# A change to a kernel

A Trainium2 kernel in raw Bass. Each change is traced through the code before it is run; then its result is given, and at the end why.

## The inputs

From the reference program:

~~~python
kernel_name = 'mk_flamingo_gated_d1_seqx_r2_9d30e7'
~~~

The reference program's inputs, by name, type and shape:

~~~text
x: float32 [4, 1024, 1024]
ctx_512: float32 [4, 1024, 256]
g_xattn: float32 [1]
g_ffn: float32 [1]
L0_xattn_W: float32 [1, 512]
L0_xattn_b: float32 [1]
L0_ffn_wg: float32 [1024, 8]
L0_ffn_W: float32 [8, 1024, 1024]
L0_ffn_b: float32 [8, 1024]
~~~

## The kernel

This version passes the check below. Parts that the changes do not touch are left out, as marked.

~~~python
from contextlib import ExitStack
import numpy as np
import concourse.bass as bass
from concourse import mybir
P = 128
F32 = mybir.dt.float32
F32R = mybir.dt.float32r
BF16 = mybir.dt.bfloat16
U32 = mybir.dt.uint32
I32 = mybir.dt.int32
ALU = mybir.AluOpType
ACT = mybir.ActivationFunctionType
AX = mybir.AxisListType
MIX = 0.6
EPS = 1e-5
def build(nc, x, ctx, g_xattn, g_ffn, mix_w, mix_b, wg, W, bias, out):
    B, S, H = x.shape
    D = ctx.shape[2]
    E = W.shape[0]
    N = B * S
    T = N // P
    K = H // P
    DC = D // P
    TB = S // P
    GR = 4
    NG = T // GR
    assert (K, TB, DC, E) == (8, 8, 2, 8) and T % GR == 0
    ROW = H + 16
    TOK, SQ, TH, MEAN, VAR, LG = H, H + 1, H + 2, H + 3, H + 4, H + 8
    RX = 16
    RTH = 4
    LEAD = 6
    CG = 32
    NCG = P // CG
    Q, NB, QW = 4, 4, H // 4
    RING = 3
    TURN = 2 * RING
    SLOTS = -(-((N + E * (P - 1)) // P + 1) // TURN) * TURN
    TAB = SLOTS + TURN
    HALF = H // 2
    PAIRS = K // 2
    MOST = PAIRS + 1
# ... lines 43 to 55 stand in the diff
            return where.enter_context(nc.sbuf_tensor(name, shape, dt))
        def sem(name):
            return st.enter_context(nc.semaphore(name))
        ident = sb("ident", [P, P])
# ... lines 60 to 73 left out
        si_half = sb("si_half", [P, T])
        raw = sb("raw", [P, 2, 2, 6])
        ln_v = sb("ln_v", [P, T])
        ln_r = sb("ln_r", [P, T])
        ln_a = sb("ln_a", [P, T])
        ln_ma = sb("ln_ma", [P, T])
        ln_b = sb("ln_b", [P, T])
# ... lines 81 to 92 left out
        pos = sb("pos", [P, T], U32)
        cnt = sb("cnt", [P, E], I32)
        n_slots_i = sb("n_slots_i", [P, E], I32)
# ... lines 96 to 102 left out
        base = sb("base", [P, TAB])
        row = sb("row", [P, TAB])
# ... lines 105 to 111 left out
        slot_tab = sb("slot_tab", [P, 4, TAB], I32)
        in_place = sb("in_place", [P, RING], I32)
        n_filled = sb("n_filled", [P, 1], I32)
        beyond = sb("beyond", [P, TAB], I32)
        scal = sb("scal", [P, RING, 8])
        ez = sb("ez", [P, E])
        scatter_row = sb("scatter_row", [P, RING], U32)
        bias_bc = sb("bias_bc", [P, 2, H])
        w_raw = sb("w_raw", [P, WR, NB, QW])
        zone = ExitStack()
        with zone:
            sb("even_weights", [P, 2, K, H], F32, zone)
            xr = sb("xr", [P, RX, ROW], F32, zone)
            th = sb("th", [P, RTH, H], F32, zone)
            ctx_in = sb("ctx_in", [P, 2, GR * D], F32, zone)
            ctx_tr = sb("ctx_tr", [P, GR, DC, P], F32, zone)
            sj = sb("sj", [P, 2, TB, P], F32, zone)
# ... lines 129 to 135 stand in the diff
                                      .rearrange("p (s e) -> p s e", e=E) for j in range(2)]
        end_by_slot = sj[:, 0, :, :].rearrange("p c n -> p (c n)")[:, 0:TAB * E].rearrange("p (s e) -> p s e", e=E)
        wt = sb("wt", [P, 2, 2, K, H], F32R)
        rows = sb("rows", [P, RING, ROW])
        xb = sb("xb", [P, 2, NB, QW])
        xt = sb("xt", [P, RING, 2, K, P], F32R)
        rb = sb("rb", [P, H])
        if zone_end > nc.sbuf_base:
            sb("gap", [P, (zone_end - nc.sbuf_base) // 4])
        pair = [st.enter_context(nc.psum_tensor(f"pair{i}", [P, 2 * HALF], F32)) for i in range(4)]
        xt_ps, out_ps = pair[0:2], pair[0:2]
        cut_a, cut_b = pair[2], pair[3]
        lgt_ps, small = pair[3][:, 0:HALF].rearrange("e (r n) -> e r n", r=GR), pair[3][:, HALF:2 * HALF]
# ... lines 149 to 151 left out
        lgt = bias_bc[:, 1, 0:HALF].rearrange("e (r n) -> e r n", r=GR)
# ... lines 153 to 156 left out
        x_landed = [sem(f"x_landed{s}") for s in range(RX)]
        ctx_landed = [sem(f"ctx_landed{s}") for s in range(2)]
        row_stored = [sem(f"row_stored{s}") for s in range(RX)]
        w_landed = [sem(f"w_landed{s}") for s in range(WR)]
        xb_landed = [sem(f"xb_landed{s}") for s in range(2)]
        rows_landed = [sem(f"rows_landed{s}") for s in range(RING)]
        out_stored = [sem(f"out_stored{s}") for s in range(RING)]
# ... lines 164 to 172 left out
        scales_ready = sem("scales_ready")
        wij_ready = sem("wij_ready")
        zeros_ready = sem("zeros_ready")
        ctx_turned = sem("ctx_turned")
# ... lines 177 to 185 stand in the diff
        th_ready = sem("th_ready")
        lin_ready = sem("lin_ready")
        xc_ready = sem("xc_ready")
        sq_ready = sem("sq_ready")
# ... lines 190 to 207 left out
        var_ready = sem("var_ready")
# ... lines 209 to 211 left out
        mean_part = sem("mean_part")
# ... lines 213 to 215 left out
        base_ready = sem("base_ready")
        summed = sem("summed")
        finished = sem("finished")
        block = st.enter_context(nc.Block())
        def ctx_home(g):
            return pair[0] if g == 1 else pair[2]
        def ctx_turned_home(g):
# ... lines 223 to 228 stand in the diff
            return t % RX
        def tile_of(rows_of, t):
            return rows_of[t // TB, t % TB]
        def group_of(rows_of, g):
# ... lines 233 to 239 left out
        def load_blocks(engine, row0, u):
            for q in (0, 2, 1, 3):
                engine.dma_start(xb[32 * q:32 * (q + 1), u % 2, :, :],
                                 in_blocks(table[bass.ds(row0, P), :], q)).then_inc(xb_landed[u % 2], 16)
        def load_rows(engine, row0, u):
            engine.dma_start(rows[:, u % RING, :], table[bass.ds(row0, P), :]).then_inc(rows_landed[u % RING], 16)
        @block.sync
        def _(sp):
# ... lines 248 to 250 left out
            def load_tile(t):
                sp.dma_start(xr[:, slot_of(t), 0:H], tile_of(x_t, t)).then_inc(x_landed[slot_of(t)], 16)
            def next_context(g):
                sp.wait_ge(ctx_turned, g - 1)
                load_context(g)
# ... lines 256 to 273 stand in the diff
                sp.dma_start(wcol[:, :], mix_w.rearrange("a (c p) -> p (a c)", p=P)).then_inc(wcol_landed, 16)
            sp.dma_start(gates[:, 0:1], g_xattn.unsqueeze(0).to_broadcast([P, 1])).then_inc(gates_landed, 16)
            sp.dma_start(gates[:, 1:2], g_ffn.unsqueeze(0).to_broadcast([P, 1])).then_inc(gates_landed, 16)
            sp.dma_start(gates[:, 2:3], mix_b.unsqueeze(0).to_broadcast([P, 1])).then_inc(gates_landed, 16)
            for t in range(4):
                load_tile(t)
            next_context(2)
            next_context(3)
            sp.wait_ge(zeros_ready, 1)
# ... lines 283 to 306 stand in the diff
                    sp.dma_start(w_raw[32 * q:32 * (q + 1), m % WR, :, :],
                                 in_blocks(W[bass.ds(e, 1), P * m:P * (m + 1), :].rearrange("a o h -> (a o) h"),
                                           q)).then_inc(w_landed[m % WR], 16)
            for m in range(WR):
# ... lines 311 to 314 left out
            for s in range(RX):
                sp.wait_ge(row_stored[s], 16 * (T // RX))
            load_blocks(sp, 0, 0)
            sp.wait_ge(slots_told, 1)
            def row_of(t):
                return sp.value_load(slot_tab[0:1, 2, bass.ds(t, 1)], min_val=0, max_val=E * N - P)
# ... lines 321 to 323 left out
            def load_next(i, n):
                for q in (0, 2, 1, 3):
                    sp.dma_start(w_raw[32 * q:32 * (q + 1), n, :, :],
                                 in_blocks(W_rows[bass.ds(P * i, P), :], q)).then_inc(w_landed[n], 16)
# ... lines 328 to 335 left out
            with sp.Fori(0, SLOTS // 2) as i:
                for r in range(2):
                    t = 2 * i + r
                    work = sp.value_load(slot_tab[0:1, 0, bass.ds(t, 1)], min_val=0, max_val=MOST)
                    with sp.If(work > 0):
                        sp.wait_ge(xb_turned, t + 2)
                        load_blocks(sp, row_of(t + 3), r + 3)
                        with sp.If(work > 1):
                            m = sp.value_load(slot_tab[0:1, 3, bass.ds(t, 1)], min_val=PAIRS, max_val=E * PAIRS - 1)
                            behind_pair(m)
                            place = sp.snap(m % PAIRS)
                            with sp.If(place < 1):
                                e = sp.snap(m // PAIRS)
                                sp.wait_ge(rb_ready, t + 1)
                                sp.dma_start(bias_bc[:, bass.ds(e % 2, 1), :].rearrange("p a h -> p (a h)"),
                                             bias[bass.ds(e, 1), :].to_broadcast([P, H])).then_inc(bias_landed, 16)
                            with sp.Else():
                                sp.nop()
                            with sp.If(work > 2):
                                with sp.Fori(0, MOST - 2) as n:
                                    more = sp.snap(work - n)
                                    with sp.If(more > 2):
# ... lines 358 to 369 left out
        def _(pool):
# ... lines 371 to 375 left out
            def settled(done, value):
                pool.wait_ge(done, value)
                pool.sem_inc(pool_passed, 1)
            nc.gpsimd.memset(wij[:, :, :], 0.0)
            link(nc.gpsimd.memset(wg_sb[:, :, :], 0.0))
            pool.sem_inc(zeros_ready, 1)
            nc.gpsimd.memset(minus_half[:, :], -0.5)
            nc.gpsimd.memset(minus_one[:, :], -1.0)
            nc.gpsimd.memset(xr[:, :, VAR + 1:LG], 0.0)
            link(nc.gpsimd.memset(ident[:, :], 0.0))
            nc.gpsimd.memset(eight_ones[:, :], 1.0)
            link(nc.gpsimd.memset(ones, 1.0))
            pool.sem_inc(ones_ready, 1)
            link(nc.gpsimd.affine_select(out=ident[:, :], in_=ident[:, :], compare_op=ALU.not_equal, fill=1.0,
                                         base=0, pattern=[[-1, P]], channel_multiplier=1))
            nc.gpsimd.tensor_copy(ones_bf[:, :], ones)
# ... lines 392 to 397 stand in the diff
            pool.sem_inc(masks_ready, 1)
            nc.gpsimd.iota(iota_pick[:, :], [[-1, E]], base=E, channel_multiplier=0,
                           allow_small_or_imprecise_dtypes=True)
            nc.gpsimd.iota(ebase[:, :], [[N, E]], base=0, channel_multiplier=0,
                           allow_small_or_imprecise_dtypes=True)
            nc.gpsimd.iota(iota_slot[:, :], [[1, TAB]], base=0, channel_multiplier=0,
                           allow_small_or_imprecise_dtypes=True)
            nc.gpsimd.iota(iota_p[:, :], [[0, 1]], base=0, channel_multiplier=1,
                           allow_small_or_imprecise_dtypes=True)
            link(nc.gpsimd.iota(cum0_f[:, :], [[N // P, E]], base=0, channel_multiplier=0,
# ... lines 408 to 410 left out
            def of_group(g, col):
                s = slot_of(GR * g)
                return xr[:, s:s + GR, col:col + 1].rearrange("p r a -> p (r a)")
# ... lines 414 to 421 stand in the diff
                link(nc.gpsimd.tensor_tensor(ln_ma[:, four], of_group(g, MEAN), ln_a[:, four], ALU.mult))
            def linear(t):
                s = slot_of(t)
                pool.wait_ge(th_ready, t + 1)
                link(nc.gpsimd.tensor_scalar(ln_b[:, t:t + 1], xr[:, s, TH:TH + 1], nc2h[:, 0:1], ln_ma[:, t:t + 1],
                                             ALU.mult, ALU.subtract))
                nc.gpsimd.tensor_scalar(xr[:, s, 0:H], xr[:, s, 0:H], ln_a[:, t:t + 1], ln_b[:, t:t + 1],
                                        ALU.mult, ALU.add).then_inc(lin_ready, 1)
            def store(t):
# ... lines 431 to 437 stand in the diff
                    bounds_check=E * N - 1, oob_is_err=False).then_inc(row_stored[s], 16)
            norm_scalars(0)
            linear(0)
            linear(1)
            for t in range(T):
                g, r = t // GR, t % GR
                if r == 2 and g + 1 < NG:
                    norm_scalars(g + 1)
                if t + 2 < T:
                    linear(t + 2)
                if r == 3 and g > 0:
                    store(GR * (g - 1))
                    store(GR * (g - 1) + 1)
                if r < 2 and g > 1:
# ... lines 452 to 469 stand in the diff
                nc.gpsimd.tensor_tensor(scal[:, k, 6:7], scal[:, k, 5:6], th2[:, 1:2], ALU.mult).then_inc(gate_part, 1)
# ... lines 471 to 476 stand in the diff
                pool.wait_ge(row_stored[s], 16 * (T // RX))
            load_rows(pool, 0, 0)
# ... lines 479 to 486 stand in the diff
                    def rows_behind(t=t, r=r, i=i):
                        row0 = pool.value_load(slot_tab[0:1, 2, bass.ds(t + 2, 1)], min_val=0, max_val=E * N - P)
                        if r:
                            settled(out_stored[r - 1], 16 * i + 16)
                        else:
                            with pool.If(i > 0):
                                settled(out_stored[RING - 1], 16 * i)
# ... lines 494 to 512 stand in the diff
                pool.wait_ge(rows_landed[(s + 2) % RING], 16 * held[s] + (16 if s else 0))
            for k in range(2):
                pool.wait_ge(xb_landed[k], 64 * ((filled + (4 - k)) // 2))
                pool.wait_ge(w_landed[k], 32 * PIECES)
        @block.scalar
        def _(act):
            def settled(done, value):
                act.wait_ge(done, value)
                act.sem_inc(act_passed, 1)
            act.wait_ge(gates_landed, 48)
            nc.scalar.activation(th2[:, :], gates[:, 0:2], ACT.Tanh).then_inc(tanh_ready, 1)
# ... lines 524 to 556 stand in the diff
                    act.wait_ge(routed, t - 1)
                nc.scalar.activation(xc_tr[:, t % 2, :, :].rearrange("p k n -> p (k n)"),
                                     xt_ps[t % 2][:, :], ACT.Copy).then_inc(xc_copied, 1)
            def logits_copy(g):
                act.wait_ge(routed, GR * (g + 1))
                if g:
                    act.wait_ge(by_token, g)
                nc.scalar.activation(lgt, lgt_ps, ACT.Copy).then_inc(lgt_copied, 1)
            for g in range(2):
                context_copy(g)
# ... lines 567 to 572 stand in the diff
                g, r = t // GR, t % GR
                if t + RTH - 1 < T:
# ... lines 575 to 587 stand in the diff
                nc.scalar.activation(
                    wt[:, bass.ds(par, 1), 0, :, P * m:P * (m + 1)].rearrange("p a k o -> p (a k) o"),
                    ps[:, :].rearrange("p (k o) -> p k o", k=K), ACT.Copy).then_inc(w_hi_ready, 1)
            def pair_high(m):
                par = act.snap((m // PAIRS) % 2)
                column = act.snap((m % PAIRS) * (2 * P))
                for n, ps in enumerate((cut_b, cut_a)):
                    act.wait_ge(w_turned, 2 * m + n + 1)
                    nc.scalar.activation(
                        wt[:, bass.ds(par, 1), 0, :, bass.ds(column + P * n, P)].rearrange("p a k o -> p (a k) o"),
                        ps[:, :].rearrange("p (k o) -> p k o", k=K), ACT.Copy).then_inc(w_hi_ready, 1)
            def xt_high(u, k, ps):
# ... lines 600 to 605 stand in the diff
                nc.scalar.activation(ez[:, :], rows[:, at, LG:LG + E].rearrange("p a e -> p (a e)"), ACT.Exp,
                                     scale=scal[:, at, 2:3].rearrange("p a e -> p (a e)"),
                                     accum_out=scal[:, at, 4:5].rearrange("p a e -> p (a e)")).then_inc(esum_ready, 1)
# ... lines 609 to 616 stand in the diff
            for m in range(4):
                cut_high(0, m, 0, (cut_a, pair[1])[m % 2])
            cut_high(0, 4, 0, cut_a)
            cut_high(0, 5, 0, pair[1])
# ... lines 621 to 626 stand in the diff
            act.wait_ge(slots_told, 1)
            with act.Fori(0, SLOTS // 2) as i:
                for r in range(2):
                    t = 2 * i + r
                    work = act.value_load(slot_tab[0:1, 0, bass.ds(t, 1)], min_val=0, max_val=MOST)
                    with act.If(work > 0):
                        settled(summed, t + 1)
                        xt_high(t + 2, act.snap((t + 2) % RING), cut_a)
                        with act.If(work > 1):
                            m = act.value_load(slot_tab[0:1, 3, bass.ds(t, 1)], min_val=PAIRS, max_val=E * PAIRS - 1)
                            pair_high(m)
                            with act.If(work > 2):
                                with act.Fori(0, MOST - 2) as n:
                                    more = act.snap(work - n)
                                    with act.If(more > 2):
                                        pair_high(act.snap(m + n + 1))
                                    with act.Else():
                                        act.nop()
                            with act.Else():
                                act.nop()
                            act.nop()
# ... lines 648 to 653 stand in the diff
                    with act.Else():
                        act.nop()
        @block.vector
        def _(dve):
# ... lines 658 to 668 left out
            def settled(done, value):
                dve.wait_ge(done, value)
                dve.sem_inc(dve_passed, 1)
            dve.wait_ge(wcol_landed, 16)
            dve.wait_ge(zeros_ready, 1)
            nc.vector.tensor_scalar(wij[:, :, 0:2], wcol[:, :].rearrange("p (a c) -> p c a", c=DC), 0.5, None,
                                    ALU.mult).then_inc(wij_ready, 1)
            dve.wait_ge(gates_landed, 48)
            nc.vector.tensor_scalar(quarter_b[:, :], gates[:, 2:3], 0.25, None, ALU.mult).then_inc(wij_ready, 1)
            dve.wait_ge(tanh_ready, 1)
            nc.vector.tensor_scalar(c2[:, :], th2[:, 0:1], MIX / 2, None, ALU.mult)
            nc.vector.tensor_scalar(c_ln[:, :], th2[:, 0:1], 1.0 - MIX, None, ALU.mult)
            nc.vector.tensor_scalar(c2h[:, :], th2[:, 0:1], MIX / 2 / H, None, ALU.mult)
            nc.vector.tensor_scalar(nc2h[:, :], th2[:, 0:1], -MIX / 2 / H, None, ALU.mult).then_inc(scales_ready, 1)
            def stats(t):
                s = slot_of(t)
                dve.wait_ge(x_landed[s], 16 * (t // RX + 1))
                for h in range(2):
                    last = nc.vector.bn_stats(raw[:, t % 2, h, :], xr[:, s, HALF * h:HALF * (h + 1)])
                last.then_inc(raw_ready, 1)
            def moments(t):
                dve.wait_ge(raw_ready, t + 1)
                nc.vector.bn_aggr(xr[:, slot_of(t), MEAN:MEAN + 2],
                                  raw[:, t % 2, :, :].rearrange("p a b -> p (a b)")).then_inc(mv_ready, 1)
            def add_tanh(t):
                s = slot_of(t)
                dve.wait_ge(lin_ready, t + 1)
                nc.vector.scalar_tensor_tensor(out=xr[:, s, 0:H], in0=th[:, t % RTH, :], scalar=c2[:, 0:1],
                                               in1=xr[:, s, 0:H], op0=ALU.mult, op1=ALU.add).then_inc(xc_ready, 1)
            def per_expert(ap):
                return ap.unsqueeze(2).to_broadcast([P, GR, E])
            def choose(g):
                s, lg = slot_of(GR * g), lg_ps
# ... lines 702 to 704 left out
                link(nc.vector.tensor_tensor(pick[:, :, :], pick[:, :, :],
                                             iota_pick[:, :].unsqueeze(1).to_broadcast([P, GR, E]), ALU.mult))
                link(nc.vector.reduce_max(top_pick[:, :], pick[:, :, :], AX.X))
                nc.vector.tensor_tensor(xr[:, s:s + GR, LG:LG + E], lg, per_expert(top[:, :]), ALU.subtract)
                nc.vector.tensor_tensor(onehot[:, g % 2, :, :], pick[:, :, :], per_expert(top_pick[:, :]),
                                        ALU.is_equal).then_inc(hot_ready, 1)
            def position(g):
# ... lines 712 to 715 left out
                nc.vector.tensor_tensor(cum[:, (g + 1) % 2, :], cum[:, g % 2, :], hot_sum[:, :],
                                        ALU.add).then_inc(cum_ready, 1)
                dve.wait_ge(ranked, g + 1)
                link(nc.vector.tensor_tensor(place[:, :, :], rank_ps, hot, ALU.mult))
                with nc.allow_low_precision("whole numbers below 2**15"):
# ... lines 721 to 724 left out
            for t in range(T):
# ... lines 726 to 729 left out
                if t + LEAD < T:
# ... lines 731 to 739 left out
            def cut_low(e, m, par, ps):
                dve.wait_ge(w_hi_ready, K * e + m + 1)
                where = wt[:, bass.ds(par, 1), :, :, P * m:P * (m + 1)]
                nc.vector.tensor_tensor(where[:, :, 1].rearrange("p a k o -> p (a k) o"),
                                        ps[:, :].rearrange("p (k o) -> p k o", k=K),
                                        where[:, :, 0].rearrange("p a k o -> p (a k) o").bitcast(F32),
# ... lines 746 to 749 left out
            def xt_low(u, k, ps):
                dve.wait_ge(xt_hi_ready, u + 1)
                at = bass.ds(k, 1)
                nc.vector.tensor_tensor(xt[:, at, 1, :, :].rearrange("p a k n -> p (a k n)"), ps[:, :],
                                        xt[:, at, 0, :, :].rearrange("p a k n -> p (a k n)").bitcast(F32),
# ... lines 755 to 759 left out
            def pair_low(m, n, ps):
# ... lines 761 to 763 left out
                where = wt[:, bass.ds(par, 1), :, :, bass.ds(column + P * n, P)]
                nc.vector.tensor_tensor(where[:, :, 1].rearrange("p a k o -> p (a k) o"),
                                        ps[:, :].rearrange("p (k o) -> p k o", k=K),
                                        where[:, :, 0].rearrange("p a k o -> p (a k) o").bitcast(F32),
                                        ALU.subtract).then_inc(w_ready, 1)
            def finish(t, par, s):
                settled(base_ready, t + 1)
                at = bass.ds(s, 1)
                nc.vector.tensor_tensor(scatter_row[:, at], rows[:, at, TOK:TOK + 1].rearrange("p a h -> p (a h)")
                                        .bitcast(I32), beyond[:, bass.ds(t, 1)], ALU.max)
                settled(summed, t + 2)
                in_row = rows[:, at, 0:H].rearrange("p a h -> p (a h)")
                nc.vector.scalar_tensor_tensor(out=in_row, in0=out_ps[par][:, :],
                                               scalar=scal[:, at, 7:8].rearrange("p a h -> p (a h)"),
                                               in1=in_row, op0=ALU.mult, op1=ALU.add).then_inc(finished, 1)
            turn_weights(0, 0, cut_a, 0)
            dve.wait_ge(xc_copied, T)
            turn_weights(0, 1, pair[1], 1)
            cut_low(0, 0, 0, cut_a)
            choose(NG - 1)
            cut_low(0, 1, 0, pair[1])
            position(NG - 1)
            dve.sem_inc(finished, 2)
# ... lines 787 to 790 left out
            slots_all = iota_slot[:, :].unsqueeze(2).to_broadcast([P, TAB, E])
            def per_slot(ap):
                return ap.unsqueeze(1).to_broadcast([P, TAB, E])
            link(nc.vector.scalar_tensor_tensor(out=cnt[:, :], in0=tot_ps, scalar=float(P - 1), in1=ebase[:, :],
                                                op0=ALU.add, op1=ALU.subtract))
# ... lines 796 to 798 left out
            link(nc.vector.tensor_tensor_scan(slot_end[:, :], eight_ones[:, :], n_slots[:, :], 0.0, ALU.mult, ALU.add))
# ... lines 800 to 802 left out
            starts = mark(nc.vector.tensor_tensor(start_by_slot, after_start, per_slot(slot_start[:, :]),
                                                  ALU.mult))
            ends = mark(nc.vector.tensor_tensor(end_by_slot, after_start, per_slot(total[:, :]),
                                                ALU.mult))
            after(begun)
            nc.vector.tensor_scalar(slot_tab[:, 1, :], n_begun[:, :], -1.0, None, ALU.add)
            nc.vector.tensor_scalar(not_last[:, :], n_begun[:, :], float(E), None, ALU.is_lt)
            nc.vector.tensor_scalar(base[:, :], n_begun[:, :], float(N), float(-N), ALU.mult, ALU.add)
# ... lines 811 to 815 left out
            link(nc.vector.scalar_tensor_tensor(out=row_f[:, :], in0=nth[:, :], scalar=float(P), in1=base[:, :],
                                                op0=ALU.mult, op1=ALU.add))
            link(nc.vector.scalar_tensor_tensor(out=row[:, :], in0=limit[:, :], scalar=float(-P), in1=row_f[:, :],
                                                op0=ALU.add, op1=ALU.min))
            link(nc.vector.tensor_tensor(row[:, :], row[:, :], base[:, :], ALU.max))
            nc.vector.tensor_copy(slot_tab[:, 2, :], row[:, :])
            nc.vector.tensor_scalar(n_filled[:, :], slot_end[:, E - 1:E], 1.0, None, ALU.mult)
            link(nc.vector.tensor_scalar(used[:, :], iota_slot[:, :], slot_end[:, E - 1:E], None, ALU.is_lt))
            link(nc.vector.tensor_scalar(done[:, :], nth[:, :], float(PAIRS), None, ALU.min))
            nc.vector.scalar_tensor_tensor(out=slot_tab[:, 3, :], in0=n_begun[:, :], scalar=float(PAIRS),
                                           in1=done[:, :], op0=ALU.mult, op1=ALU.add)
            nc.vector.tensor_scalar(to_do[:, 0:TAB - 1], nth[:, 1:TAB], 0.0, float(PAIRS), ALU.is_equal, ALU.mult)
            link(nc.vector.tensor_scalar(kinds[:, :], done[:, :], 1.0, float(PAIRS), ALU.add, ALU.min))
# ... lines 829 to 831 left out
            link(nc.vector.tensor_tensor(to_do[:, :], to_do[:, :], not_last[:, :], ALU.mult))
            link(nc.vector.tensor_scalar(to_do[:, :], to_do[:, :], 1.0, None, ALU.add))
            with nc.allow_low_precision("whole numbers"):
                nc.vector.reduce_sum(in_place[:, :], used[:, :].rearrange("p (a s) -> p s a", s=RING), AX.X)
            nc.vector.tensor_tensor(slot_tab[:, 0, :], to_do[:, :], used[:, :], ALU.mult).then_inc(slots_told, 1)
# ... lines 837 to 849 left out
            nc.vector.tensor_tensor(row_f[:, :], row_f[:, :], row[:, :], ALU.subtract)
            link(nc.vector.tensor_tensor(limit[:, :], limit[:, :], row[:, :], ALU.subtract))
            nc.vector.tensor_scalar(row_f[:, :], row_f[:, :], iota_p[:, 0:1], float(NOBODY), ALU.is_gt, ALU.mult)
            link(nc.vector.tensor_scalar(limit[:, :], limit[:, :], iota_p[:, 0:1], float(NOBODY), ALU.is_le, ALU.mult))
# ... lines 854 to 856 left out
            with dve.Fori(0, SLOTS // 2) as i:
                for r in range(2):
                    t = 2 * i + r
                    work = dve.value_load(slot_tab[0:1, 0, bass.ds(t, 1)], min_val=0, max_val=MOST)
                    with dve.If(work > 0):
                        dve.wait_ge(xt_ready, t + 2)
                        turn_rows(t + 2, i + 1, r, cut_a)
                        home = dve.snap((t + 2) % RING)
                        with dve.If(work > 1):
                            m = dve.value_load(slot_tab[0:1, 3, bass.ds(t, 1)], min_val=PAIRS, max_val=E * PAIRS - 1)
# ... lines 867 to 872 left out
                            settled(w_ready, 2 * m + 2)
                            with dve.If(work > 2):
                                with dve.Fori(0, MOST - 2) as n:
                                    more = dve.snap(work - n)
                                    with dve.If(more > 2):
# ... lines 878 to 882 left out
                                        settled(w_ready, 2 * m1 + 2)
# ... lines 884 to 890 left out
                        finish(t, r, dve.snap(t % RING))
# ... lines 892 to 894 left out
        def _(pe):
            pe.wait_ge(ones_ready, 1)
            for n in range(8):
                nc.tensor.matmul(pair[1][:, 0:P], ones, ones, start=True, stop=True)
            pe.wait_ge(masks_ready, 2)
# ... lines 900 to 906 stand in the diff
                        last = nc.tensor.transpose(ctx_home(g)[:, P * n:P * (n + 1)],
                                                   ctx_in[:, g % 2, P * n:P * (n + 1)], ident[:, :])
                last.then_inc(ctx_turned, 1)
            def sum_context(g):
                pe.wait_ge(ctx_copied, g + 1)
                for d in range(DC):
                    for c in range(GR):
# ... lines 914 to 919 stand in the diff
                    pe.wait_ge(xc_copied, t - 1)
                for k in range(K):
                    last = nc.tensor.transpose(xt_ps[t % 2][:, P * k:P * (k + 1)],
                                               xr[:, slot_of(t), P * k:P * (k + 1)], ident[:, :])
                last.then_inc(xc_turned, 1)
            def route(t):
# ... lines 926 to 929 left out
                for n in range(K // NCG):
                    for j in range(NCG):
                        last = nc.tensor.matmul(lgt_ps[CG * j:CG * (j + 1), r, :], wg_sb[:, NCG * n + j, :],
# ... lines 933 to 942 left out
            def rank(g):
                pe.wait_ge(hot_ready, g + 1)
                pe.wait_ge(cum_ready, g + 1)
                nc.tensor.matmul(rank_ps, ones_bf[:, :],
                                 cum[:, g % 2, :].unsqueeze(1).to_broadcast([P, GR, E]), start=True, stop=False)
                for r in range(GR - 1):
                    nc.tensor.matmul(rank_ps[:, r + 1:GR, :], ones_bf[:, :],
                                     onehot[:, g % 2, r, :].unsqueeze(1).to_broadcast([P, GR - 1 - r, E]),
# ... lines 951 to 953 left out
            for g in range(2):
                turn_context(g)
            pe.wait_ge(wcol_landed, 16)
# ... lines 957 to 964 stand in the diff
                if r == 1 and g > 0:
                    logits_by_token(g - 1)
                if r == 2 and g > 0:
                    rank(g - 1)
                if t:
                    route(t - 1)
                for n in range(2, NG):
                    if ctx_turn_tile(n) == t:
# ... lines 973 to 978 stand in the diff
            pe.wait_ge(cum_ready, NG + 1)
            nc.tensor.matmul(tot_ps, ones_bf[:, :], cum[:, NG % 2, :], start=True, stop=True).then_inc(totalled, 1)
            def multiply(t, r, e, par):
                pe.wait_ge(xt_ready, t + 1)
                pe.wait_ge(finished, t + 1)
                for h in range(2):
                    pe.wait_ge(w_ready, K * e + K // 2 * (h + 1))
                    for k in range(K):
                        for n, (x_part, w_part) in enumerate(((0, 0), (0, 1), (1, 0))):
                            last = nc.tensor.matmul(
                                out_ps[r % 2][:, HALF * h:HALF * (h + 1)], xt[:, r % RING, x_part, k, :],
                                wt[:, bass.ds(par, 1), w_part, k, HALF * h:HALF * (h + 1)]
# ... lines 991 to 993 left out
            pe.sem_inc(summed, 1)
            pe.wait_ge(slots_told, 1)
            with pe.Fori(0, SLOTS // TURN) as i:
                for r in range(TURN):
                    t = TURN * i + r
                    work = pe.value_load(slot_tab[0:1, 0, bass.ds(t, 1)], min_val=0, max_val=MOST)
                    with pe.If(work > 0):
                        e = pe.value_load(slot_tab[0:1, 1, bass.ds(t, 1)], min_val=0, max_val=E - 1)
# ... lines 1002 to 1004 left out
def kernel(**inputs):
# ... lines 1006 to 1010 left out
    for name in names:
        a = np.ascontiguousarray(inputs[name])
        arrays[f"in_{name}"] = a
        args.append(nc.dram_tensor(f"in_{name}", a.shape, mybir.dt.from_np(a.dtype), kind="ExternalInput").ap())
    shape = inputs["x"].shape
    args.append(nc.dram_tensor("out_x", shape, F32, kind="ExternalOutput").ap())
# ... lines 1017 to 1019 left out
~~~

## The check

Each version is built for the chip and then run in the instruction-level simulator with its race detector on. The run must end, and the outputs must be finite and agree with the reference within bounds. A version can fail by a data race, a semaphore race, a deadlock, NaN or inf, wrong values, a read of memory that it has not written, or a refusal by the build. The simulator fills memory that was never written with NaN and refuses most reads of bytes that still belong to an earlier tile.

## Change 1, to the kernel above

~~~diff
--- before.py
+++ after.py
@@ -43,13 +43,11 @@
     NOBODY = 2 * N
     WR = 3
     PIECES = E * K
-    x_t = x.rearrange("b (p c) h -> b c p h", c=TB)
+    x_t = x.rearrange("b (c p) h -> b c p h", c=TB)
     ctx_t = ctx.rearrange("b (a c p) d -> b a p c d", a=TB // GR, c=GR)
     out_rows = out.rearrange("b s h -> (b s) h")
     W_rows = W.rearrange("a o h -> (a o) h")
     table = nc.dram_tensor("table", [E * N, ROW], F32, kind="Internal").ap()
-    ctx_rows = nc.dram_tensor("ctx_rows", [NG * P, P], F32, kind="Internal").ap()
-    by_kind = ctx_rows.rearrange("(x r) n -> r x n", r=CG)
     st = ExitStack()
     with st:
         def sb(name, shape, dt=F32, where=st):
@@ -129,7 +127,8 @@
             xc_tr = sb("xc_tr", [P, 2, K, P], F32, zone)
             wij = sb("wij", [P, DC, CG], where=zone)
             wg_sb = sb("wg_sb", [P, K, CG], where=zone)
-            ctx_sums = sb("ctx_sums", [P, 2, P], where=zone)
+            ctx_sums = sb("ctx_sums", [P, P], where=zone)
+            row_j = sb("row_j", [P, GR, P], where=zone)
             zone_end = nc.sbuf_base
         lower_f, ones = th[:, RTH - 1, 0:P], th[:, RTH - 2, 0:P]
         after_start, start_by_slot = [ctx_tr[:, :, :, :].rearrange("p c d n -> p (c d n)")[:, TAB * E * j:TAB * E * (j + 1)]
@@ -177,9 +176,10 @@
         ctx_copied = sem("ctx_copied")
         ctx_summed = sem("ctx_summed")
         sums_ready = sem("sums_ready")
-        sums_stored = [sem(f"sums_stored{s}") for s in range(2)]
-        sj_landed = [sem(f"sj_landed{s}") for s in range(2)]
-        si_landed = [sem(f"si_landed{s}") for s in range(2)]
+        spread = sem("spread")
+        sj_ready = sem("sj_ready")
+        si_ready = sem("si_ready")
+        rows_here = sem("rows_here")
         raw_ready = sem("raw_ready")
         mv_ready = sem("mv_ready")
         tok_ready = sem("tok_ready")
@@ -223,6 +223,10 @@
             return xc_tr[:, 1, :, :].rearrange("p (c d) n -> p c d n", c=GR) if g == 1 else ctx_tr[:, :, :, :]
         def ctx_sum(g):
             return ctx_home(g)[:, 0:P]
+        def sj_sum(g):
+            return ctx_home(g)[:, HALF:2 * HALF].rearrange("p (c n) -> p c n", c=GR)
+        def si_sum(g):
+            return ctx_home(g)[:, 0:GR]
         def ctx_turn_tile(g):
             return 2 * (g - 2) if g < 4 else GR * (g - 3)
         def slot_of(t):
@@ -256,18 +260,6 @@
             def next_tile(t):
                 sp.wait_ge(row_stored[slot_of(t)], 16)
                 load_tile(t)
-            def load_scores(b):
-                for k in range(2):
-                    sp.wait_ge(sums_stored[k], 16 * (b + 1))
-                if b >= 2:
-                    sp.wait_ge(th_ready, TB * (b - 1))
-                sp.dma_start(sj[:, b % 2, :, :], by_kind[1, TB * b:TB * (b + 1), :].unsqueeze(0)
-                             .to_broadcast([P, TB, P])).then_inc(sj_landed[b % 2], 16)
-                with nc.allow_non_contiguous_dma(reason="8 numbers a row"):
-                    for c in range(TB):
-                        sp.dma_start(si_half[P // TB * c:P // TB * (c + 1), TB * b:TB * (b + 1)],
-                                     by_kind[0, TB * b + c, :].rearrange("(i k) -> i k", k=TB)).then_inc(
-                                         si_landed[b % 2], 16)
             for g in range(2):
                 load_context(g)
             with nc.allow_non_contiguous_dma(reason="512 weights, once, as columns"):
@@ -283,24 +275,15 @@
             sp.dma_start(wg_sb[:, :, 0:E], wg.rearrange("(k p) e -> p k e", p=P)).then_inc(wg_landed, 16)
             for t in range(4, 8):
                 load_tile(t)
-            load_scores(0)
             for t in range(8, RX):
                 load_tile(t)
             sp.dma_start(bias_bc[:, 0, :], bias[0:1, :].to_broadcast([P, H])).then_inc(bias_landed, 16)
-            next_context(4)
-            next_context(5)
-            load_scores(1)
-            next_context(6)
+            for g in range(4, 7):
+                next_context(g)
             for t in range(RX, RX + 2):
                 next_tile(t)
             next_context(7)
-            for t in range(RX + 2, RX + 5):
-                next_tile(t)
-            load_scores(2)
-            for t in range(RX + 5, RX + 12):
-                next_tile(t)
-            load_scores(3)
-            for t in range(RX + 12, T):
+            for t in range(RX + 2, T):
                 next_tile(t)
             def load_piece(e, m):
                 for q in (0, 2, 1, 3):
@@ -392,6 +375,8 @@
             link(nc.gpsimd.affine_select(out=lower_f, in_=ones, compare_op=ALU.is_gt, fill=0.0,
                                          base=0, pattern=[[1, P]], channel_multiplier=-1))
             nc.gpsimd.tensor_copy(lower_bf[:, :], lower_f).then_inc(masks_ready, 1)
+            for c in range(GR):
+                nc.gpsimd.tensor_copy(row_j[:, c, :], ident[:, CG * c + 1:CG * c + 2].to_broadcast([P, P]))
             link(nc.gpsimd.tensor_tensor(fold[:, :], ident[:, 0:E], ident[:, CG:CG + E], ALU.add))
             for j in range(2, NCG):
                 link(nc.gpsimd.tensor_tensor(fold[:, :], fold[:, :], ident[:, CG * j:CG * j + E], ALU.add))
@@ -414,8 +399,8 @@
             def norm_scalars(g):
                 four = slice(GR * g, GR * (g + 1))
                 pool.wait_ge(mv_ready, GR * (g + 1))
-                nc.gpsimd.iota(of_group(g, TOK).bitcast(I32), [[1, GR]],
-                               base=S * (g // 2) + GR * (g % 2), channel_multiplier=TB).then_inc(tok_ready, 1)
+                nc.gpsimd.iota(of_group(g, TOK).bitcast(I32), [[P, GR]],
+                               base=S * (g // 2) + GR * P * (g % 2), channel_multiplier=1).then_inc(tok_ready, 1)
                 link(nc.gpsimd.tensor_scalar(ln_v[:, four], of_group(g, VAR), EPS, None, ALU.add))
                 link(nc.gpsimd.tensor_tensor(ln_r[:, four], ln_v[:, four], minus_half[:, :], ALU.pow))
                 link(nc.gpsimd.tensor_scalar(ln_a[:, four], ln_r[:, four], c_ln[:, 0:1], 1.0, ALU.mult, ALU.add))
@@ -431,7 +416,7 @@
                 s = slot_of(t)
                 pool.wait_ge(pos_ready, t // GR + 1)
                 pool.wait_ge(tok_ready, t // GR + 1)
-                pool.wait_ge(sq_ready, t + 1)
+                pool.wait_ge(xc_ready, t + 1)
                 nc.gpsimd.indirect_dma_start(
                     out=table, out_offset=bass.IndirectOffsetOnAxis(ap=pos[:, t:t + 1], axis=0),
                     in_=xr[:, s, :], in_offset=None,
@@ -452,18 +437,20 @@
                     store(GR * (g - 2) + 2 + r)
             for t in range(T - GR - 2, T):
                 store(t)
-            def slot_scalars(u, n, k, meanwhile):
+            def slot_scalars(u, n, k, meanwhile, before_base):
                 settled(rows_landed[k], 16 * n + 16)
-                nc.gpsimd.tensor_scalar(scal[:, k, 0:1], rows[:, k, SQ:SQ + 1], 1.0 / H, EPS,
-                                        ALU.mult, ALU.add).then_inc(var_ready, 1)
+                pool.sem_inc(rows_here, 1)
                 nc.gpsimd.tensor_scalar(scal[:, k, 1:2], rows[:, k, TH:TH + 1], c2h[:, 0:1], c2[:, 0:1],
                                         ALU.mult, ALU.add).then_inc(mean_part, 1)
+                settled(mean_part, u + 1)
+                nc.gpsimd.tensor_tensor(scal[:, k, 3:4], scal[:, k, 1:2], rows[:, k, MEAN:MEAN + 1], ALU.add)
+                meanwhile()
+                settled(sq_ready, u + 1)
+                nc.gpsimd.tensor_scalar(scal[:, k, 0:1], scal[:, k, 0:1], 1.0 / H, EPS,
+                                        ALU.mult, ALU.add).then_inc(var_ready, 1)
                 settled(var_ready, u + 1)
                 nc.gpsimd.tensor_tensor(scal[:, k, 2:3], scal[:, k, 0:1], minus_half[:, 0:1],
                                         ALU.pow).then_inc(rstd_ready, 1)
-                settled(mean_part, u + 1)
-                nc.gpsimd.tensor_tensor(scal[:, k, 3:4], scal[:, k, 1:2], rows[:, k, MEAN:MEAN + 1], ALU.add)
-                meanwhile()
                 settled(esum_ready, u + 1)
                 nc.gpsimd.tensor_tensor(scal[:, k, 5:6], scal[:, k, 4:5], minus_one[:, :], ALU.pow).then_inc(rec_ready, 1)
                 settled(rec_ready, u + 1)
@@ -471,6 +458,7 @@
                 settled(gate_part, u + 1)
                 nc.gpsimd.tensor_tensor(scal[:, k, 7:8], scal[:, k, 6:7], scal[:, k, 2:3], ALU.mult).then_inc(
                     gate_ready, 1)
+                before_base()
                 settled(rb_ready, u + 1)
                 nc.gpsimd.tensor_tensor(rows[:, k, 0:H], rows[:, k, 0:H], rb[:, :], ALU.add).then_inc(base_ready, 1)
             for s in range(RX):
@@ -479,8 +467,10 @@
             def second_rows():
                 pool.wait_ge(slots_told, 1)
                 load_rows(pool, pool.value_load(slot_tab[0:1, 2, 1:2], min_val=0, max_val=E * N - P), 1)
-            slot_scalars(0, 0, 0, second_rows)
+            slot_scalars(0, 0, 0, second_rows, lambda: None)
             pool.wait_ge(limits_told, 1)
+            held = [pool.value_load(in_place[0:1, s:s + 1], min_val=1, max_val=SLOTS) for s in range(RING)]
+            filled = pool.value_load(n_filled[0:1, 0:1], min_val=E, max_val=SLOTS - 1)
             with pool.Fori(0, SLOTS // RING) as i:
                 for r in range(RING):
                     t = RING * i + r
@@ -494,19 +484,18 @@
                             with pool.Else():
                                 pool.nop()
                         load_rows(pool, row0, r + 2)
-                    work = pool.value_load(slot_tab[0:1, 0, bass.ds(t, 1)], min_val=0, max_val=MOST)
-                    with pool.If(work > 0):
-                        slot_scalars(t + 1, i + (r + 1) // RING, (r + 1) % RING, rows_behind)
+                    def store_slot(t=t, r=r):
                         settled(finished, t + 3)
                         nc.gpsimd.indirect_dma_start(
                             out=out_rows,
                             out_offset=bass.IndirectOffsetOnAxis(ap=scatter_row[:, r:r + 1], axis=0),
                             in_=rows[:, r, 0:H], in_offset=None,
                             bounds_check=N - 1, oob_is_err=False).then_inc(out_stored[r], 16)
+                    work = pool.value_load(slot_tab[0:1, 0, bass.ds(t, 1)], min_val=0, max_val=MOST)
+                    with pool.If(work > 0):
+                        slot_scalars(t + 1, i + (r + 1) // RING, (r + 1) % RING, rows_behind, store_slot)
                     with pool.Else():
                         pool.nop()
-            held = [pool.value_load(in_place[0:1, s:s + 1], min_val=1, max_val=SLOTS) for s in range(RING)]
-            filled = pool.value_load(n_filled[0:1, 0:1], min_val=E, max_val=SLOTS - 1)
             for s in range(RING):
                 pool.wait_ge(out_stored[s], 16 * held[s])
             for s in range(RING):
@@ -524,33 +513,33 @@
             def context_copy(g):
                 act.wait_ge(ctx_turned, g + 1)
                 if g > 1:
-                    act.wait_ge(ctx_summed, g)
+                    act.wait_ge(spread, g)
                 nc.scalar.activation(ctx_turned_home(g).rearrange("p c d n -> p (c d n)"), ctx_home(g)[:, :],
                                      ACT.Copy).then_inc(ctx_copied, 1)
             def context_sums(g):
                 act.wait_ge(ctx_summed, g + 1)
-                if g >= 2:
-                    act.wait_ge(sums_stored[g % 2], 16 * (g // 2))
-                nc.scalar.activation(ctx_sums[:, g % 2, :], ctx_sum(g), ACT.Identity,
+                if g:
+                    act.wait_ge(spread, g)
+                nc.scalar.activation(ctx_sums[:, :], ctx_sum(g), ACT.Identity,
                                      bias=quarter_b[:, 0:1]).then_inc(sums_ready, 1)
-                act.wait_ge(sums_ready, g + 1)
-                act.dma_start(ctx_rows[P * g:P * (g + 1), :], ctx_sums[:, g % 2, :]).then_inc(sums_stored[g % 2], 16)
+            def context_spread(g):
+                b = g // 2
+                act.wait_ge(spread, g + 1)
+                if b >= 2:
+                    act.wait_ge(th_ready, TB * (b - 1))
+                nc.scalar.activation(si_half[:, GR * g:GR * (g + 1)], si_sum(g), ACT.Copy).then_inc(si_ready, 1)
+                nc.scalar.activation(sj[:, b % 2, GR * (g % 2):GR * (g % 2 + 1), :].rearrange("p c n -> p (c n)"),
+                                     sj_sum(g).rearrange("p c n -> p (c n)"), ACT.Copy).then_inc(sj_ready, 1)
             def half_tanh(t):
                 b = t // TB
-                if t % TB == 0:
-                    act.wait_ge(sj_landed[b % 2], 16 * (b // 2 + 1))
-                    act.wait_ge(si_landed[b % 2], 16 * TB * (b // 2 + 1))
+                act.wait_ge(sj_ready, 2 * b + 2)
+                act.wait_ge(si_ready, 2 * b + 2)
                 act.wait_ge(mv_ready, t + 1)
                 if t >= RTH:
                     act.wait_ge(xc_ready, t - RTH + 1)
-                    act.wait_ge(sq_ready, t - RTH + 1)
                 nc.scalar.activation(th[:, t % RTH, :], sj[:, b % 2, :, :].rearrange("p c n -> p (c n)"),
                                      ACT.Tanh, bias=si_half[:, t:t + 1],
                                      accum_out=xr[:, slot_of(t), TH:TH + 1]).then_inc(th_ready, 1)
-            def square(t):
-                act.wait_ge(xc_ready, t + 1)
-                nc.scalar.activation(th[:, t % RTH, :], xr[:, slot_of(t), 0:H], ACT.Square,
-                                     accum_out=xr[:, slot_of(t), SQ:SQ + 1]).then_inc(sq_ready, 1)
             def copy_turned(t):
                 act.wait_ge(xc_turned, t + 1)
                 if t >= 2:
@@ -567,6 +556,7 @@
             act.wait_ge(wij_ready, 2)
             for g in range(2):
                 context_sums(g)
+                context_spread(g)
             for t in range(RTH - 1):
                 half_tanh(t)
             for t in range(T):
@@ -575,13 +565,13 @@
                     half_tanh(t + RTH - 1)
                 if r == 1 and g > 0:
                     logits_copy(g - 1)
-                square(t)
                 copy_turned(t)
                 for n in range(2, NG):
                     if ctx_turn_tile(n) == t:
                         context_copy(n)
                     if ctx_turn_tile(n) + 1 == t:
                         context_sums(n)
+                        context_spread(n)
             logits_copy(NG - 1)
             def cut_high(e, m, par, ps):
                 act.wait_ge(w_turned, K * e + m + 1)
@@ -600,6 +590,13 @@
                 act.wait_ge(xb_turned, u + 1)
                 nc.scalar.activation(xt[:, bass.ds(k, 1), 0, :, :].rearrange("p a k n -> p (a k n)"), ps[:, :],
                                      ACT.Copy).then_inc(xt_hi_ready, 1)
+            def square(u, k):
+                settled(rows_here, u + 1)
+                if not isinstance(u, int):
+                    settled(base_ready, u)
+                at = bass.ds(k, 1)
+                nc.scalar.activation(rb[:, :], rows[:, at, 0:H].rearrange("p a h -> p (a h)"), ACT.Square,
+                                     accum_out=scal[:, at, 0:1].rearrange("p a e -> p (a e)")).then_inc(sq_ready, 1)
             def exp_sum(u, k):
                 settled(rstd_ready, u + 1)
                 at = bass.ds(k, 1)
@@ -609,8 +606,7 @@
             def scaled_bias(u, k, e, par):
                 settled(bias_landed, 16 * e + 16)
                 settled(gate_ready, u + 1)
-                if not isinstance(u, int):
-                    settled(base_ready, u)
+                settled(sq_ready, u + 1)
                 nc.scalar.activation(rb[:, :], bias_bc[:, bass.ds(par, 1), :].rearrange("p a h -> p (a h)"),
                                      ACT.Identity, bias=scal[:, bass.ds(k, 1), 3:4].rearrange("p a e -> p (a e)"),
                                      scale=scal[:, bass.ds(k, 1), 6:7].rearrange("p a e -> p (a e)")).then_inc(rb_ready, 1)
@@ -621,6 +617,7 @@
             xt_high(0, 0, cut_b)
             cut_high(0, 6, 0, cut_a)
             cut_high(0, 7, 0, pair[1])
+            square(0, 0)
             exp_sum(0, 0)
             scaled_bias(0, 0, 0, 0)
             xt_high(1, 1, cut_b)
@@ -648,6 +645,7 @@
                         with act.Else():
                             act.nop()
                         behind = act.snap((t + 1) % RING)
+                        square(t + 1, behind)
                         exp_sum(t + 1, behind)
                         e1 = act.value_load(slot_tab[0:1, 1, bass.ds(t + 1, 1)], min_val=0, max_val=E - 1)
                         scaled_bias(t + 1, behind, e1, act.snap(e1 % 2))
@@ -900,7 +898,8 @@
             def turn_context(g):
                 pe.wait_ge(ctx_landed[g % 2], 16 * (g // 2 + 1))
                 if g > 1:
-                    pe.wait_ge(sums_ready, 1 if g == 2 else g)
+                    pe.wait_ge(si_ready, 1 if g == 2 else g)
+                    pe.wait_ge(sj_ready, 1 if g == 2 else g)
                 for c in range(GR):
                     for d in range(DC):
                         n = DC * c + d
@@ -914,6 +913,12 @@
                         last = nc.tensor.matmul(ctx_sum(g)[CG * c:CG * (c + 1), :], wij[:, d, :],
                                                 ctx_turned_home(g)[:, c, d, :], start=(d == 0), stop=(d == DC - 1))
                 last.then_inc(ctx_summed, 1)
+            def spread_context(g):
+                pe.wait_ge(sums_ready, g + 1)
+                for c in range(GR):
+                    nc.tensor.matmul(sj_sum(g)[:, c, :], row_j[:, c, :], ctx_sums[:, :], start=True, stop=True)
+                nc.tensor.matmul(si_sum(g), ctx_sums[:, :], ident[:, :].rearrange("p (c r) -> p r c", r=CG)[:, 0, :],
+                                 start=True, stop=True).then_inc(spread, 1)
             def turn_tile(t):
                 pe.wait_ge(xc_ready, t + 1)
                 if t >= 2:
@@ -957,8 +962,10 @@
             pe.wait_ge(wij_ready, 1)
             for g in range(2):
                 sum_context(g)
+                spread_context(g)
             pe.wait_ge(wg_landed, 16)
-            pe.wait_ge(sums_ready, 2)
+            pe.wait_ge(si_ready, 2)
+            pe.wait_ge(sj_ready, 2)
             for t in range(T):
                 g, r = t // GR, t % GR
                 turn_tile(t)
@@ -973,6 +980,7 @@
                         turn_context(n)
                     if ctx_turn_tile(n) + 1 == t:
                         sum_context(n)
+                        spread_context(n)
             route(T - 1)
             logits_by_token(NG - 1)
             rank(NG - 1)
~~~

### Trace

1. Hunks in order.
 - `x_t` is regrouped to "(c p)".
 - `ctx_rows`/`by_kind` are removed.
 - `ctx_sums` shrinks to [P, P]; `row_j` [P, GR, P] is added.
 - Semaphores `spread`, `sj_ready`, `si_ready`, `rows_here` replace the five-DMA set.
 - `sj_sum` (second half of `ctx_home`, one bank) and `si_sum` (columns 0:4) are added.
 - SP loses `load_scores`.
 - Pool fills `row_j`, changes the TOK iota, drops `sq_ready` from `store`, reorders `slot_scalars`, and moves the output scatter to `before_base`.
 - ACT replaces stores with `context_spread`; `square` moves to the slot loop and writes `rb`, `scal[...,0]`.
 - PE gains `spread_context`.

2. Token mapping. Tile t, partition p is now row `P*(t%TB)+p` of batch t//TB. The iota gives `S*(g//2) + 512*(g%2) + 128*r + p`. With S=1024 and GR=4 these agree, and TOK is consistent. `ctx_t` groups tokens as (a c p), so column p of context tile c is token 128*c'+p, where c' = 4*(g%2)+c.

3. Scores. `sum_context` puts, for chunk c, rows 32c+0 (i part) and 32c+1 (j part) into `ctx_sum`, since `wij[:, :, 0:2]` holds the two columns, scaled 0.5. ACT adds `quarter_b` to every row, so i and j together give half the bias. `row_j[q, c, m]` = ident[q, 32c+1], so the matmul `row_j.T @ ctx_sums` gives row 32c+1 broadcast to all partitions: sj for chunk c in token order. The old sj came from `by_kind[1]`, also token order.
 `si_sum` = ctx_sums.T @ ident columns {0,32,64,96}: out[m, c] = ctx_sums[32c, m], the i score of token 128c+m. Under the new tile mapping, tile 4g+c, partition m is that token, and `si_half[:, 4g:4g+4]` receives it. Values agree.

4. Unwritten inputs. Do the 128 rows of `ctx_sums` hold NaN anywhere? Each chunk writes 32 columns of `wij`, memset to 0, so all four 32-row groups are written. Full rows 0..127 are therefore finite. `row_j` is written by Pool copies from `ident`, before PE uses it?

5. `row_j` ordering. The copies come after `masks_ready` gets its first increment (`lower_bf`) and before `link(...)` of fold and the left-out lines; `pool.sem_inc(masks_ready, 1)` follows. PE waits `masks_ready, 2` before anything that spreads. `link` is in the left-out lines and appears to attach an increment and wait; the unlinked copies carry none. `pool.sem_inc` is a sequencer instruction and the sequencer waits only for dispatch, so it alone is no completion signal. However, the fold links that follow wait for later Pool instructions' completion. The Trainium skill, on the GPSIMD engine, says consecutive Pool instructions do not synchronise cores, but each core takes its own share in order, and an instruction completes when all eight cores are done; so completion of a later linked fold implies every core finished the earlier copies. Other existing plain writes have the same form: `memset(wij)` then linked `wg_sb` then `sem_inc(zeros_ready)`. Closed by the fold links.

6. PSUM in `spread_context`. `sums_ready` g+1 follows ACT's read of `ctx_sum(g)` in bank 0 of the home. `si_sum` then overwrites bank 0 columns 0:4; `sj_sum` uses bank 1, whose content (the turned context) ACT read under `ctx_copied`, awaited in `sum_context`. Each `start=True` matmul is closed alone, so cleared bits in bank 1 disturb no open sum. Moving operand for si is a 32-step fp32 column AP of 4 elements: legal.
 Only the last matmul increments `spread`; matmuls complete in order per the TensorE page, so sj is covered.

7. Homes: pair[2] for g≠1, pair[0] for g=1. After g=0 spreads into pair[2], `turn_context(2)` waits `si_ready` 1 and `sj_ready` 1, i.e. ACT has read both. For g≥3 it waits g: spread g-1 read. For g=1, pair[0] is next written by `turn_tile(0)`, behind `si_ready`/`sj_ready` 2. Counts match: each group increments each once.

8. `ctx_tr` and `ctx_sums`. `context_copy(g)`, g>1, waits `spread, g`, so `sum_context(g-1)` matmuls, earlier on PE, are done. `context_sums(g)` waits `spread, g`, so `ctx_sums` readers of g-1 are done. g=1 copies to `xc_tr[:,1]`; its reader, sum 1, precedes the first `xc_copied` write at t=1, itself behind `xc_turned`, later on PE.

9. Possible deadlock at startup? PE: sum 0, spread 0 waits `sums_ready` 1 from ACT, which runs `context_sums(0)` then waits spread 1. PE proceeds to sum 1, spread 1. No cycle. In the loop, at t = turn tile+1: ACT reaches `context_sums(n)` after `copy_turned(t)`; PE runs `turn_tile(t)`, route(t-1), then sum and spread, waiting on ACT's sums. ACT waits nothing further of PE before that. PE's `ctx_turn_tile` values 0,2,4,8,12,16 for n=2..7. `context_spread(n)` for b≥2 (n≥4) waits `th_ready, 8*(b-1)`.
 n=4 spreads at t=5; ACT has by then issued `half_tanh(8)` (t+3), so th_ready 9 ≥ 8 arrives. n=6 at t=13: needs 16; half_tanh(16) issued at t=13. But does `half_tanh(16)` require sj of batch 2: `sj_ready` ≥ 6, i.e. groups 4 and 5. Group 5: turn tile 8, spread at t=9. Done. half_tanh(8) at t=5 needs `sj_ready` ≥ 4, groups 2, 3: turn tiles 0, 2; spread at 1 and 3. half_tanh(24) at t=21 needs 8: group 7 at t=17. For n=7 at t=17: th_ready 16 fine.

10. `half_tanh` reuse of `th` waits `xc_ready, t-RTH+1`; `square` no longer uses `th`, so dropping `sq_ready` is sound. Is `lower_f, ones` in `th` slots 3, 2 still safe? half_tanh(2) writes `ones`; `ones` is last read by Pool before `masks_ready` and by PE's warm matmuls, both before `spread`, which half_tanh follows. Fine.

11. `store` waits `xc_ready` t+1 (DVE's last write of columns 0:H). Column SQ of the row is now never written: `xr[:, :, VAR+1:LG]` is memset, that is H+5..H+7; SQ = H+1 is not covered. The indirect store sends `xr[:, s, :]`, whole ROW of H+16. The columns of `xr` past H are: TOK (iota), TH (`accum_out` of tanh), MEAN/VAR (`bn_aggr` writes MEAN:MEAN+2), H+5..H+7 (memset to 0.0), LG..LG+7 (`choose`). The only printed writer of SQ was the removed `square(t)`, `accum_out=xr[:, slot_of(t), SQ:SQ+1]`. Loads fill 0:H only. Could an unshown line write SQ? Lines 371–375 and 726–739 are unchanged, and a second writer beside the old square is not visible.

12. Earlier tenants of those bytes: `xr` stands in the zone right after `even_weights`; the later tensors `wt`, `rows` alias it only after all stores. So at `store(0)` column SQ of slot 0 holds the NaN fill, 4 bytes on each of 128 partitions, and so on for all 16 slots. The DMA source `xr[:, s, :]` names them. From `table` they go to `rows[:, k, SQ]` through `load_rows`. No engine reads `rows` SQ now: `scal[:, k, 0:1]` comes from the new `square`, so the output itself is not poisoned.

13. Is such a source noticed? The kernel's `memset(xr[:, :, VAR + 1:LG], 0.0)` clears three pad columns that no arithmetic shown uses; its only visible purpose is that the row store reads them. That points to a check on what the DMA reads, and SQ now lacks the same cover.

14. Slot loop. `square(u)` settles `rows_here` u+1 and `base_ready` u, so Pool's read of `rb` is over; `scaled_bias` settles `sq_ready`, ordering the two `rb` writes. `square(0, 0)` puts `rb` over old zone bytes (about 172–176 KiB of the overlay, touching `xc_tr`, `wg_sb`, `row_j`); it runs after all `row_stored`, which follow routing, so the PE readers are done. `scal[k,0]` is rewritten by Pool after `sq_ready`. Pool's later add into `rows` settles `rb_ready`, later than square's read.

15. The moved scatter: at t it waits `finished, t+3`, from `finish(t)`, which needs `base_ready` t+1 (previous trip) and `summed` t+2. The last count of Pool's trip that ACT for t+1 needs is `gate_ready`, incremented before `before_base`. No cycle. `rows_behind` at t waits for the store of t-1, issued a trip earlier. `held`/`filled` load after `limits_told`, behind the writes of `in_place` and `n_filled`.

16. Ranking. Schedules, banks and values of the context path hold, with `turn_context`'s two waits closing the riskiest PSUM reuse. What remains is certain on every schedule if checked: the first row store reads SQ, which nothing writes any more. The forecast is a failure on a read of never-written memory; the doubt is whether a copied, never-used column is refused or reported as NaN at all; if it is neither, the kernel would pass.

Verdict before the run: it reads memory that it has not written, or goes out of bounds (chance of passing: 36 in 100).

### Result

The version read memory that it had not written, or went out of bounds.

~~~text
RuntimeError: Attempt to read data for sbuf tensor xr (id: 69) accessed memory that's partially uninitialized
~~~

## Trying a fix

Steps 11 and 12 found this fault. The message's tensor `xr` (id 69) is the source of the row store, `in_=xr[:, s, :]`, whose column SQ lost its only printed writer, the removed `square(t)`. The memset that starts at `VAR + 1` does not reach it, so SQ needs a memset of its own.

~~~diff
--- before.py
+++ after.py
@@ -365,4 +365,5 @@
             nc.gpsimd.memset(minus_half[:, :], -0.5)
             nc.gpsimd.memset(minus_one[:, :], -1.0)
+            nc.gpsimd.memset(xr[:, :, SQ:SQ + 1], 0.0)
             nc.gpsimd.memset(xr[:, :, VAR + 1:LG], 0.0)
             link(nc.gpsimd.memset(ident[:, :], 0.0))
~~~

The new memset writes SQ in all 16 slots of `xr` once, and later loads fill only columns 0:H, so every row store reads a written column. It stands beside the pad memset, before the same linked Pool instructions, and takes no space and no count. The remaining doubt is a second fault that the first hid: the shared `rb`, the moved output scatter, the final waits or the new PSUM reuse of `pair`. Chance of passing: 72 in 100.

The patched version passed the check.

The run confirms that a defined `SQ` column satisfies the read check and that no second fault follows in the simulator; the patched version was not run on a chip. It cures the unwritten read and gives up nothing printed: the new memset adds no wait, and the sum of squares stays in the slot loop. No printed line computes with the column, so by the printed code the zeros change no output; they only define the bytes that the row store copies. That the memset is complete before the first row store follows from the printed wait on `tok_ready` in `store`, which a later Pool iota increments; it does not need the left-out `link`. The message names only `xr`; that the row store did the reading is inferred from the code.

## Why change 1 failed

The rule comes from the check above and the printed message: a DMA's source may not cover SBUF bytes that were never written, even when they are only copied. Before the change `square(t)` filled the column through its `accum_out`, and `store` waited on `sq_ready`, so the column was written before each row left.

By the printed code a chip would only carry a stray word through `table` into `rows`, where no printed line of the failing version reads it.

The trace in hindsight. Step 11 decided it, by listing the writers of the columns past H, and step 12 followed the column to the store and onward. One slip: step 1 says "the five-DMA set"; the diff removes three lists of two semaphores, `sums_stored`, `sj_landed` and `si_landed`, six in all. The turn tiles 0, 2, 4, 8, 12, 16 and the `rb` span of about 172 to 176 KiB hold when recounted.

Step 5 leaned on the unprinted `link`, and step 11 on unprinted lines having no second writer of `SQ`; the message agrees with the latter. The first result settles step 16's doubt: a copied, otherwise unused column is refused. The patched version's pass fits steps 3 to 10 and 14 to 15, in the simulator only.

To carry over. When a change moves a computation that filled one column of a record, check whether a whole-record copy such as `in_=xr[:, s, :]` still reads that column, and which remaining line writes it, even if no later arithmetic uses it.
